# Graph layer with neighbour max aggregation, then masked attention with ELU

A Trainium2 kernel in raw Bass, and a series of changes to it. Each change is traced through the code, then its result is given.

At the sizes run, N is 4096 and D is 128, so T = 32 tiles of 128 nodes form NG = 8 groups of GR = 4. Per tile, the Scalar and Tensor engines turn the adjacency into masks and keys, the Vector engine picks up to 40 neighbours, the Pool gathers their normalised rows into one half of `G`, and the Vector engine takes their maximum and adds it to `x_sb`. Each finished group is normalised and projected, and its attention blocks are formed by `weigh` on the Vector engine, `multiply` on the Tensor engine into PSUM, and `add_up` into `attended`; `divide` and `finish` then apply the quotient, ELU and residual. Counting semaphores order the engines, and `dve.drain()` orders dependent work inside the Vector queue. A branch on `redo` recomputes the result by a slower path when the short lists or denominators are not good enough.

## The inputs

The reference program's inputs, by name, type and shape:

~~~text
x: float32 [4096, 128]
adj: int32 [4096, 4096]
L1_gnn_W: float32 [128, 128]
L1_gnn_a: float32 [256, 1]
~~~

## The kernel

This version passes the check below. Parts that the changes do not touch are left out, as marked.

~~~python
from contextlib import ExitStack
import concourse.bass as bass
from concourse import mybir
from concourse.alu_op_type import AluOpType as ALU
F32 = mybir.dt.float32
BF16 = mybir.dt.bfloat16
FP8 = mybir.dt.float8e4
U8 = mybir.dt.uint8
I32 = mybir.dt.int32
U32 = mybir.dt.uint32
ACT = mybir.ActivationFunctionType
X = mybir.AxisListType.X
P = 128
TOP = 8
SLOTS = 40
OFTEN = SLOTS - TOP
SURE = 8
GR = 4
EPS = 1e-5
ALPHA = 0.2
REST = 1.0 - ALPHA
NEG_FILL = -9000000000000000.0
SLACK = 1.001
LEAST_DEN = 1e-18
MOST_DEN = 1e30
def gnn_layers(nc, x, adj, W, a, out):
    N, D = x.shape
    T = N // P
    NG = T // GR
    GP = GR * P
    CAND = T * TOP
    KC = 512 // P
    NK = T // KC
    TB = 1024 // P
    NT = T // TB
    D1 = D + 1
    XC = 4
    XT = T // XC
    AHEAD = GR * NG
    LUMP = (NG + 1) // 2
    ctx = ExitStack()
    with ctx:
        def sb(name, shape, dt=F32):
            return ctx.enter_context(nc.sbuf_tensor(name, shape, dt))
        def ps(name, shape, dt=F32):
            return ctx.enter_context(nc.psum_tensor(name, shape, dt))
        def sem(name):
            return ctx.enter_context(nc.semaphore(name))
        h_rows = nc.dram_tensor("h_rows", [N, D], F32, kind="Internal").ap()
        maskT_rows = nc.dram_tensor("maskT_rows", [T, P, T, P], U8, kind="Internal").ap()
        adj_t = sb("adj_t", [P, 2, N], I32)
        x_sb = sb("x_sb", [P, T, D])
        G = sb("G", [P, 2, SLOTS, D])
# ... lines 54 to 59 left out
        M = blocks[:, GR * GP:].bitcast(U8).rearrange("p (b n i q) -> p b n i q", b=2, n=LUMP, i=GR)
# ... lines 61 to 63 left out
        mask_bytes = masks[:, N // 2:].bitcast(U8).rearrange("p (b t i) -> p b t i", b=2, t=T)
        assert GR * GP * 4 + 2 * LUMP * GR * GP <= blocks[:].free_nbytes()
        cand = sb("cand", [P, CAND])
        nbrs = sb("nbrs", [P, SLOTS])
# ... lines 68 to 77 left out
        redo = sb("redo", [1, 1], I32)
        nbr_row = sb("nbr_row", [P, D])
        more_row = sb("more_row", [P, D])
        stats = sb("stats", [P, XT, 6])
        mv = sb("mv", [P, T, 2])
        rstd = sb("rstd", [P, T])
        shift = sb("shift", [P, T])
        h2 = sb("h2", [P, GR, D])
        h2T_g = sb("h2T_g", [P, GP])
        WhT_g = sb("WhT_g", [P, GP])
        lam = sb("lam", [P, T])
        g_col = sb("g_col", [P, T])
        ident = sb("ident", [P, P])
        ident_b = sb("ident_b", [P, P], BF16)
        down_b = sb("down_b", [P, P], BF16)
        seg_b = sb("seg_b", [P, T, P], BF16)
        ones = sb("ones", [P, P])
        W_sb = sb("W_sb", [D, D])
        WT_sb = sb("WT_sb", [D, D])
        a_sb = sb("a_sb", [D, 2])
        a1_all = sb("a1_all", [D, P])
        a2_all = sb("a2_all", [D, P])
        Wa = sb("Wa", [D, 2])
        bound = sb("bound", [P, 2])
        r_bias = sb("r_bias", [P, 1])
        g_bias = sb("g_bias", [P, 1])
        s_col = sb("s_col", [P, T])
        neg_max = sb("neg_max", [P, 2])
        den = sb("den", [P, 2])
        rden = sb("rden", [P, T])
        hp = sb("hp", [P, D])
        hm = sb("hm", [P, D])
        he = sb("he", [P, D])
        res = sb("res", [P, 2, D])
        G0 = G[:, 0, 0:T, :]
        G1 = G[:, 1, 0:T, :]
        key = masks[:]
        nbr_max = attended[:].rearrange("p t d -> p (t d)")[:, 0:N].rearrange("p (t d) -> p t d", t=T)
        Wh = Whg[:].rearrange("p t d -> p (t d)")[:, 0:N].rearrange("p (t d) -> p t d", t=T)
        h2T = key
        WhT = adj_t[:, 1].bitcast(F32)
        p_T = [ps(f"p_T{i}", [P, 1024], BF16) for i in range(2)]
        p_key = [ps(f"p_key{i}", [P, 512]) for i in range(2)]
        p_att = [ps(f"p_att{i}", [P, 512]) for i in range(2)]
        p_grp = ps("p_grp", [P, 512])
        p_small = ps("p_small", [P, 512])
        x_in = [sem(f"x_in{c}") for c in range(XC)]
        w_in = sem("w_in")
        consts = sem("consts")
        WT_ready = sem("WT_ready")
        WT_copied = sem("WT_copied")
        Wa_ready = sem("Wa_ready")
        Wa_sq = sem("Wa_sq")
        norm_ready = sem("norm_ready")
        bound_ready = sem("bound_ready")
        bias_ready = sem("bias_ready")
        var_ready = sem("var_ready")
        std_ready = sem("std_ready")
        h_ready = sem("h_ready")
        h_stored = sem("h_stored")
        adj_in = [sem(f"adj_in{b}") for b in range(2)]
        sign_ready = sem("sign_ready")
        T_ready = sem("T_ready")
        T_copied = sem("T_copied")
        mask_stored = [sem(f"mask_stored{b}") for b in range(2)]
        key_ready = sem("key_ready")
        key_used = sem("key_used")
        passed = sem("passed")
        act_passed = sem("act_passed")
        pe_passed = sem("pe_passed")
        sp_passed = sem("sp_passed")
        slots_known = sem("slots_known")
        degT_ready = sem("degT_ready")
        lists_ready = sem("lists_ready")
        zeroed = sem("zeroed")
        turn = sem("turn")
        gathered = [sem(f"gathered{b}") for b in range(2)]
# ... lines 155 to 199 left out
        CH = N // T
        def lump(g, q):
            if q == 0:
                return 0, (g + 1) // 2, g * g, (g * g + 1) // 2
            if q == 1:
                return (g + 1) // 2, g // 2 + 1, g * g + (g + 1) // 2, ((g + 1) * (g + 1) + 1) // 2
            if q == 2:
                return 0, g // 2, g * g + g + 1, (g * g + g) // 2
            return g // 2, (g + 1) // 2, g * g + g + 1 + g // 2, ((g + 1) * (g + 2)) // 2
        def due(g, q):
            if q == GR - 1:
                return g, 0
            return None if isinstance(g, int) and g == 0 else (g - 1, q + 1)
        def group_of(g, q, d):
            return (d, g) if q < 2 else (g, d)
        def part(eng, g, q, lo, hi, body):
            first, n, number, _ = lump(g, q)
            if isinstance(g, int):
                for k in range(lo, min(hi, n)):
                    body(first + k, number + k, k)
                return
            most = lump(NG - 2 if q == 0 else NG - 3, q)[1]
            if lo >= most:
                return
# ... lines 224 to 229 left out
        def over_groups(eng, step):
            for q in range(GR):
                step(0, q)
            with eng.Fori(1, NG - 1) as g:
                for q in range(GR):
                    step(g, q)
        def in_range(t):
            return t if isinstance(t, int) else nc.s_assert_within(
                t, 0, T - 1, skip_runtime_bounds_check_because="inside unless_last for the last group")
        def unless_last(eng, g, body):
            if isinstance(g, int):
                body()
            else:
                with eng.If(g < NG - 2):
                    body()
        FIRST_LAST = lump(NG - 2, 1)[2]
        def pair_of(n):
            return (p_att, p_key)[(n - FIRST_LAST) % 2]
        def elu_pos(b):
            return G[:, b, 0:GR, :]
        def elu_neg(b):
            return G[:, b, GR:2 * GR, :]
        def elu_e(b):
            return G[:, b, 2 * GR:3 * GR, :]
        def elu_out(b):
            return G[:, b, 3 * GR:4 * GR, :]
        @block.sync
        def _(sp):
# ... lines 258 to 267 left out
            def load_adj(t, q):
                sp.wait_ge(sign_ready, t + 1)
                sp.dma_start(adj_t[:, q % 2], adj_tiles[in_range(t + 2)]).then_inc(adj_in[q % 2], 16)
            def store_mask(t, q):
                sp.wait_ge(T_copied, NT * (t + 1))
                sp.sem_inc(sp_passed, 1)
                sp.dma_start(maskT_rows[t], mask_bytes[:, q % 2]).then_inc(mask_stored[q % 2], 16)
            def load_lump(g, q):
                if q == 0:
                    for k in range(2):
                        sp.wait_ge(mask_stored[k], 16 * (GR // 2) * (g + 1))
                if isinstance(g, int) and lump(g, q)[1] == 0:
                    return
                b = q % 2
                def one(d, n, k):
                    I, J = group_of(g, q, d)
                    sp.dma_start(M[:, b, k] if isinstance(k, int) else M[:, b, bass.ds(k, 1)].rearrange("p n i q -> p (n i) q"),
                                 maskT_rows.rearrange("(I i) p (J j) r -> I J p i (j r)", i=GR, j=GR)[I, J])\
                        .then_inc(M_in[b], 16)
                read = ((g * (2 * g - 1) + 1) // 2, g * g, g * g + (g + 1) // 2, g * g + g + 1)[q]
                sp.wait_ge(w_ready, AHEAD + GR * read)
                sp.sem_inc(sp_passed, 1)
                part(sp, g, q, 0, LUMP, one)
            def step(g, q):
                t = GR * (g + 1) + q
                if q < 2:
                    load_adj(t, q)
                else:
                    unless_last(sp, g, lambda: load_adj(t, q))
                if not (q < 2 and isinstance(g, int) and g == 0):
                    load_lump(*((g - 1, q + 2) if q < 2 else (g, q - 2)))
                store_mask(t, q)
# ... lines 300 to 303 left out
            def store_out(g, b):
                sp.wait_ge(out_ready, g + 1)
                sp.dma_start(out_groups[g], elu_out(b)).then_inc(out_stored[b], 16)
# ... lines 307 to 341 left out
        def _(pool):
            pool.memset(ones[:], 1.0).then_inc(consts, 1)
            pool.iota(down_b[:], [[0, P]], base=P, channel_multiplier=-1,
                      allow_small_or_imprecise_dtypes=True).then_inc(consts, 1)
            pool.wait_ge(consts, 2)
            for m, src in ((ident_b, ones), (ident, ones), (down_b, down_b)):
                pool.affine_select(out=m[:], in_=src[:], compare_op=ALU.is_equal, fill=0.0,
                                   base=0, pattern=[[-1, P]], channel_multiplier=1).then_inc(consts, 1)
            pool.iota(seg_b[:], [[-P, T], [0, P]], base=N - P, channel_multiplier=0,
                      allow_small_or_imprecise_dtypes=True).then_inc(consts, 1)
            pool.wait_ge(consts, 6)
            pool.affine_select(out=seg_b[:], in_=seg_b[:], compare_op=ALU.is_equal, fill=0.0,
                               base=0, pattern=[[0, T], [-1, P]], channel_multiplier=1).then_inc(consts, 1)
            pool.memset(G[:], 0.0).then_inc(consts, 1)
            pool.memset(attended[:], 0.0).then_inc(consts, 1)
            pool.wait_ge(consts, 9)
            pool.wait_ge(h_stored, 16 * XC)
            def gather(b, k):
                pool.indirect_dma_start(
                    G[:, b, k, :], None, h_rows, bass.IndirectOffsetOnAxis(ap=idx[:, b, k:k + 1], axis=0),
                    bounds_check=N - 1, oob_is_err=False).then_inc(gathered[b], 16)
            def gather_while(b, k, n):
                with pool.If(n > k):
                    gather(b, k)
                    if k + 1 < SLOTS:
                        gather_while(b, k + 1, n)
            with pool.Fori(0, T // 2) as i:
                for b in range(2):
                    pool.wait_ge(lists_ready, 2 * i + b + 1)
                    pool.wait_ge(zeroed, 2 * i + b + 1)
                    pool.sem_inc(turn, 1)
                    n = pool.value_load(n_slots[0:1, b:b + 1], min_val=0, max_val=SLOTS)
                    for k in range(SURE):
# ... lines 375 to 377 left out
        def _(act):
            def wait(s, value):
                act.wait_ge(s, value)
                act.sem_inc(act_passed, 1)
            def mask(t, b, turn2):
                act.wait_ge(adj_in[b], 16 * (turn2 + 1))
                if not (isinstance(t, int) and t == 0):
                    act.wait_ge(T_ready, NT * t)
                act.activation(sign, adj_t[:, b], ACT.Sign, accum_out=sign_sum[:, b:b + 1]).then_inc(sign_ready, 1)
                if not (isinstance(t, int) and t < 2):
                    act.wait_ge(mask_stored[b], 16 * turn2)
                    act.wait_ge(key_ready, NK * (t - 1))
                for k in range(NT):
                    wait(T_ready, NT * t + k + 1)
                    act.activation(maskT[:, b, k * TB:(k + 1) * TB, :], p_T[k % 2][:], ACT.Relu, saturate=False).then_inc(T_copied, 1)
            def zero(t, b):
                act.wait_ge(reduced, t - 1)
                act.memzero(G[:, b]).then_inc(zeroed, 1)
            def norm(g):
                act.wait_ge(var_ready, g + 2)
                act.activation(rstd[:, 0:GR], rstd[:, 0:GR], ACT.Sqrt).then_inc(std_ready, 1)
                act.wait_ge(shift_ready, g + 2)
                for q in range(GR):
                    last = act.activation(h2[:, q, :], x_sb[:, bass.ds(GR * g + q, 1), :].rearrange("p t d -> p (t d)"),
                                          ACT.Relu, bias=shift[:, q:q + 1], scale=rstd[:, q:q + 1])
                last.then_inc(h2_ready, 1)
            def copy_group(g):
                act.wait_ge(grp_mm, 4 * g + 1)
                act.activation(h2T_g[:], p_grp[:], ACT.Copy).then_inc(grp_copied, 1)
                act.wait_ge(grp_mm, 4 * g + 2)
                act.activation(WhT_g[:], p_grp[:], ACT.Copy).then_inc(grp_copied, 1)
            def weigh_group(g):
                tiles = bass.ds(GR * g, GR)
                act.wait_ge(grp_mm, 4 * g + 3)
                act.activation(r_all[:, bass.ds(GP * g, GP)], p_grp[:], ACT.Exp, bias=r_bias[:], scale=REST)
                act.activation(lam[:, tiles], p_small[:, P:P + GR], ACT.Exp, bias=r_bias[:], scale=-REST)
                act.activation(g_col[:, tiles], p_small[:, P:P + GR], ACT.Exp, bias=g_bias[:]).then_inc(grp_copied, 1)
                wait(grp_mm, 4 * g + 4)
                act.drain()
                for q in range(GR):
                    t = bass.ds(GR * g + q, 1)
                    act.activation(Whg[:, t, 0:D].rearrange("p t d -> p (t d)"), p_grp[:, q * P:(q + 1) * P], ACT.Copy,
                                   scale=g_col[:, t])
                act.activation(Whg[:, tiles, D:D1].rearrange("p t o -> p (t o)"), g_col[:, tiles], ACT.Copy).then_inc(grp_copied, 1)
            act.sem_inc(zeroed, 2)
            mask(0, 0, 0)
            act.wait_ge(var_ready, 1)
            act.activation(rstd[:], rstd[:], ACT.Sqrt).then_inc(std_ready, 1)
            act.wait_ge(shift_ready, 1)
            for t in range(T):
                last = act.activation(h_sb[:, t, :], x_sb[:, t, :], ACT.Relu, bias=shift[:, t:t + 1], scale=rstd[:, t:t + 1])
                if (t + 1) % XT == 0:
                    last.then_inc(h_ready, 1)
            mask(1, 1, 0)
            act.wait_ge(WT_ready, 1)
            act.activation(WT_sb[:], p_grp[:, 0:D], ACT.Copy).then_inc(WT_copied, 1)
            act.wait_ge(norm_ready, 1)
            act.activation(bound[:], p_small[:, 0:2], ACT.Sqrt, scale=float(D)).then_inc(bound_ready, 1)
            act.wait_ge(lists_ready, 1)
            for q in range(2, GR):
                mask(q, q % 2, q // 2)
                zero(q, q % 2)
            act.wait_ge(bias_ready, 1)
            def step(g, q):
                t = GR * (g + 1) + q
                mask(t, q % 2, 2 * (g + 1) + q // 2)
                if q == 3:
                    weigh_group(g)
                zero(t, q % 2)
                if q == 1:
                    norm(g)
                if q == 2:
                    copy_group(g)
# ... lines 451 to 483 left out
        def _(pe):
            def transposes(t):
                pe.wait_ge(sign_ready, t + 1)
                for k in range(NT):
                    if not (isinstance(t, int) and NT * t + k < 2):
                        pe.wait_ge(T_copied, NT * t + k - 1)
                    for s in range(TB):
                        j = k * TB + s
                        last = pe.transpose(p_T[k % 2][:, s * P:(s + 1) * P], sign[:, j * P:(j + 1) * P], ident_b[:])
                    last.then_inc(T_ready, 1)
            def keys(t, b):
                for c in range(NK):
                    pe.wait_ge(T_copied, NT * t + c * KC // TB + 1)
                    if not (isinstance(t, int) and NK * t + c < 2):
                        pe.wait_ge(key_used, NK * t + c - 1)
                    pe.sem_inc(pe_passed, 1)
                    for s in range(KC):
                        one, seg = maskT[:, b, c * KC + s, :], p_key[c % 2][:, s * P:(s + 1) * P]
                        pe.matmul(seg, one, down_b[:], start=True, stop=False)
                        last = pe.matmul(seg, one, seg_b[:, c * KC + s, :], start=False, stop=True)
                    last.then_inc(key_ready, 1)
            def turn_degree(t, b):
                if not (isinstance(t, int) and t == 0):
                    pe.wait_ge(slots_known, t)
                pe.matmul(p_small[0:1, 0:P], sign_sum[:, b:b + 1], ident[:], start=True, stop=True).then_inc(degT_ready, 1)
            def turn_h2(g):
                pe.wait_ge(h2_ready, g + 1)
                if not (isinstance(g, int) and g == 0):
                    pe.wait_ge(grp_copied, 4 * g)
                for q in range(GR):
                    last = pe.transpose(p_grp[:, q * P:(q + 1) * P], h2[:, q, :], ident[:])
                last.then_inc(grp_mm, 1)
            def make_WhT(g):
                pe.wait_ge(grp_copied, 4 * g + 1)
                pe.matmul(p_grp[:], W_sb[:], h2T_g[:], start=True, stop=True).then_inc(grp_mm, 1)
            def make_s_and_t(g, t):
                pe.wait_ge(grp_copied, 4 * g + 2)
                pe.wait_ge(slots_known, t + 1)
                for q in range(GR):
                    pe.matmul(p_small[:, P + q:P + q + 1], WhT_g[:, q * P:(q + 1) * P], a_sb[:, 1:2], start=True, stop=True)
                pe.matmul(p_grp[:], a1_all[:], WhT_g[:], start=True, stop=True).then_inc(grp_mm, 1)
            def make_Wh(g):
                pe.wait_ge(grp_copied, 4 * g + 3)
                for q in range(GR):
                    last = pe.matmul(p_grp[:, q * P:(q + 1) * P], h2T_g[:, q * P:(q + 1) * P], W_sb[:], start=True, stop=True)
                last.then_inc(grp_mm, 1)
            def multiply(g, q, d, n, banks, added):
                I, J = group_of(g, q, d)
                pe.wait_ge(att_added, added)
                for j in range(GR):
                    pe.wait_ge(w_ready, AHEAD + GR * n + j + 1)
                    for i in range(GR):
                        last = pe.matmul(banks[i // 2][:, i % 2 * D1:(i % 2 + 1) * D1], weights[:, j, i * P:(i + 1) * P],
                                         Whg[:, bass.ds(GR * J + j, 1), :].rearrange("p t d -> p (t d)"),
                                         start=(j == 0 and i % 2 == 0), stop=(j == GR - 1 and i % 2 == 1),
                                         skip_group_check=True)
                    last.then_inc(w_used, 1)
            def attend(g, q, k):
                if k == 0:
                    pe.wait_ge(grp_copied, 4 * g + 4)
                part(pe, g, q, k, k + 1, lambda d, n, k: multiply(g, q, d, n, p_att, n + 1))
            def attend_last(g, q):
                pe.wait_ge(grp_copied, 4 * g + 4)
                first, blocks, number, _ = lump(g, q)
                for k in range(blocks):
                    n = number + k
                    multiply(g, q, first + k, n, pair_of(n), n + 1 if n == FIRST_LAST else n)
                    if (g, q) == (NG - 2, 3):
                        if k == 0:
                            make_WhT(NG - 1)
                        elif k == 1:
                            make_s_and_t(NG - 1, T - 1)
                        elif k == 2:
                            make_Wh(NG - 1)
            pe.wait_ge(consts, 4)
            transposes(0)
            turn_degree(0, 0)
            pe.wait_ge(consts, 7)
            for q in range(GR):
                keys(q, q % 2)
                if q == 1:
                    pe.wait_ge(w_in, 48)
                    pe.transpose(p_grp[:, 0:D], W_sb[:], ident[:]).then_inc(WT_ready, 1)
                    pe.wait_ge(WT_copied, 1)
                    pe.wait_ge(slots_known, 2)
                    pe.matmul(p_small[:, 0:2], WT_sb[:], a_sb[:], start=True, stop=True).then_inc(Wa_ready, 1)
                    pe.wait_ge(Wa_sq, 1)
                    pe.matmul(p_small[:, 0:2], ones[:], Wa[:], start=True, stop=True).then_inc(norm_ready, 1)
                    pe.wait_ge(bound_ready, 1)
                transposes(q + 1)
                turn_degree(q + 1, (q + 1) % 2)
            def step(g, q):
                t = GR * (g + 1) + q
                now = due(g, q)
                def next_tile():
                    transposes(t + 1)
                    if q != 2:
                        turn_degree(t + 1, (q + 1) % 2)
                keys(t, q % 2)
                if q == 2:
                    turn_h2(g)
                if now:
                    attend(*now, 0)
                if q == 2:
                    make_WhT(g)
                if now:
                    attend(*now, 1)
                if q == GR - 1:
                    unless_last(pe, g, next_tile)
                else:
                    next_tile()
                if q == 2:
                    make_s_and_t(g, t)
                if now:
                    attend(*now, 2)
                if q == 2:
                    make_Wh(g)
                    pe.wait_ge(grp_copied, 4 * g + 3)
                    turn_degree(t + 1, (q + 1) % 2)
            over_groups(pe, step)
            attend_last(NG - 2, 1)
            attend_last(NG - 2, 2)
            turn_h2(NG - 1)
            assert lump(NG - 2, 3)[1] >= 3
            attend_last(NG - 2, 3)
            for q in range(GR):
                attend_last(NG - 1, q)
            pe.wait_ge(lost_ready, 1)
            pe.matmul(p_small[0:1, 0:1], lost_row[:, 0:1], ones[:, 0:1], start=True, stop=True).then_inc(lost_sum, 1)
            pe.wait_ge(redo_known, 1)
            with pe.If(pe.value_load(redo[0:1, 0:1], min_val=0, max_val=1)):
                pe.wait_ge(h2_all, 1)
                for g in range(T // 4):
                    if g >= 2:
                        pe.wait_ge(hT_copied, g - 1)
                    for q in range(4):
                        last = pe.transpose(p_key[g % 2][:, q * P:(q + 1) * P], h_sb[:, 4 * g + q, :], ident[:])
                    last.then_inc(hT_ready, 1)
                for g in range(T // 4):
                    pe.wait_ge(hT_copied, g + 1)
                    if g:
                        pe.wait_ge(W_copied, 4 * g)
                    else:
                        pe.wait_ge(hT_copied, T // 4)
                    pe.matmul(p_att[0][:], W_sb[:], h2T[:, g * 512:(g + 1) * 512], start=True, stop=True).then_inc(W_mm, 1)
                    for q in range(4):
                        last = pe.matmul(p_att[1][:, q * P:(q + 1) * P], h2T[:, (4 * g + q) * P:(4 * g + q + 1) * P], W_sb[:],
                                         start=True, stop=True)
                    last.then_inc(W_mm, 1)
                    pe.wait_ge(W_copied, 4 * g + 1)
# ... lines 634 to 662 left out
        def _(dve):
            V = nc.vector
            def then(ins):
                dve.drain()
                return ins
            def wait(s, value):
                dve.wait_ge(s, value)
                dve.sem_inc(passed, 1)
            then(V.memset(landed_i[:], 0))
            dve.sem_inc(w_used, GR)
            dve.sem_inc(w_ready, AHEAD)
            dve.sem_inc(att_added, 1)
            def moments(t, q):
                tile = x_sb[:, bass.ds(t, 1), :].rearrange("p t d -> p (t d)")
                then(V.bn_stats(stats[:, 0, :], tile))
                V.bn_aggr(mv[:, q, :], stats[:, 0, :])
            def variance(tiles):
                dve.drain()
                return V.tensor_scalar(rstd[:, tiles], mv[:, tiles, 1:2].rearrange("p t o -> p (t o)"), EPS, None, ALU.add)
            def scale_and_shift(tiles):
                then(V.reciprocal(rstd[:, tiles], rstd[:, tiles]))
                return V.scalar_tensor_tensor(shift[:, tiles], mv[:, tiles, 0:1].rearrange("p t o -> p (t o)"), -1.0,
                                              rstd[:, tiles], ALU.mult, ALU.mult)
            for c in range(XC):
                dve.wait_ge(x_in[c], 16)
                for t in range(XT):
                    V.bn_stats(stats[:, t, :], x_sb[:, c * XT + t, :])
                dve.drain()
                for t in range(XT):
                    V.bn_aggr(mv[:, c * XT + t, :], stats[:, t, :])
                dve.drain()
            variance(slice(0, T)).then_inc(var_ready, 1)
            def count(t, b):
                dve.wait_ge(degT_ready, t + 1)
                V.tensor_scalar(deg_junk[:], p_small[0:1, 0:P], float(SLOTS), None, ALU.min, ALU.max,
                                accum_out=deg_max[:]).then_inc(slots_known, 1)
                dve.drain()
                then(V.tensor_scalar(deg_max[:], deg_max[:], float(SURE), None, ALU.max))
                V.tensor_copy(n_slots[:, b:b + 1], deg_max[:])
                then(V.scalar_tensor_tensor(landed_i[:, b:b + 1], deg_max[:], 16.0, landed_i[:, b:b + 1], ALU.mult, ALU.add))
            def find(t, b):
                for c in range(NK):
                    wait(key_ready, NK * t + c + 1)
                    for s in range(KC):
                        j = c * KC + s
                        last = V.max(cand[:, j * TOP:(j + 1) * TOP], p_key[c % 2][:, s * P:(s + 1) * P])
                    last.then_inc(key_used, 1)
            def take(r):
                then(V.max(nbrs[:, r * TOP:(r + 1) * TOP], cand[:]))
            def drop(r):
                then(V.match_replace(cand[:], nbrs[:, r * TOP:(r + 1) * TOP], cand[:], 0.0))
            def begin_lists(t):
                dve.drain()
                V.tensor_reduce(lost[:, 0, bass.ds(t, 1)], cand[:].rearrange("p (s k) -> p s k", k=TOP)[:, :, TOP - 1], axis=X, op=ALU.max)
                V.memset(nbrs[:, OFTEN:], 0.0)
                for r in range(2):
                    take(r)
                    drop(r)
            def end_lists(t, b):
# ... lines 722 to 730 left out
                V.tensor_scalar(idx[:, b], nbrs[:], -1.0, float(N), ALU.mult, ALU.add)
                dve.drain()
                V.scalar_tensor_tensor(lost[:, 1, bass.ds(t, 1)], sign_sum[:, b:b + 1], degree[:], nbrs[:, SLOTS - 1:SLOTS],
                                       ALU.not_equal, ALU.max).then_inc(lists_ready, 1)
            def reduce(t, b):
                tile = x_sb[:, bass.ds(t, 1), :].rearrange("p t d -> p (t d)")
                landed = dve.value_load(landed_i[0:1, b:b + 1], min_val=16, max_val=16 * SLOTS * T)
                n = dve.value_load(n_slots[0:1, b:b + 1], min_val=SURE, max_val=SLOTS)
                dve.wait_ge(gathered[b], landed)
                V.tensor_reduce(nbr_row[:], G[:, b, 0:OFTEN].rearrange("p k d -> p d k"), axis=X, op=ALU.max)
                with dve.If(n > OFTEN):
                    then(V.tensor_reduce(more_row[:], G[:, b, OFTEN:].rearrange("p k d -> p d k"), axis=X, op=ALU.max))
                    V.tensor_tensor(nbr_row[:], nbr_row[:], more_row[:], ALU.max)
                dve.drain()
                dve.sem_inc(reduced, 1)
                V.tensor_tensor(tile, tile, nbr_row[:], ALU.add)
            def attend_in(g, q):
                wait(grp_copied, 4 * g + 4)
                wait(M_in[q % 2], 16 * lump(g, q)[3])
            def weigh(g, q, d, n, k):
                I, J = group_of(g, q, d)
                r = r_all[:, bass.ds(GP * I, GP)].rearrange("p (i r) -> p i r", i=GR)
                for j in range(GR):
                    dve.wait_ge(w_used, GR * n + j + 1)
                    mask = (M[:, q % 2, k, :, j * P:(j + 1) * P] if isinstance(k, int) else
                            M[:, q % 2, bass.ds(k, 1), :, j * P:(j + 1) * P].rearrange("p n i q -> p (n i) q"))
                    V.scalar_tensor_tensor(weights[:, j, :].rearrange("p (i r) -> p i r", i=GR), r,
                                           lam[:, bass.ds(GR * J + j, 1)], mask, ALU.max, ALU.mult).then_inc(w_ready, 1)
            def add_up(g, q, d, n, banks=p_att):
                I, J = group_of(g, q, d)
                dve.wait_ge(w_used, GR * n + 2 * GR)
                for h in range(2):
                    rows_h = attended[:, bass.ds(GR * I + 2 * h, 2), :].rearrange("p t d -> p (t d)")
                    last = V.tensor_tensor(rows_h, rows_h, banks[h][:, 0:2 * D1], ALU.add)
                last.then_inc(att_added, 1)
            def weigh_one(now, k):
                if now:
                    part(dve, *now, k, k + 1, lambda d, n, k: weigh(*now, d, n, k))
            def add_one(now, k):
                if now:
                    part(dve, *now, k, k + 1, lambda d, n, k: add_up(*now, d, n))
            count(0, 0)
            find(0, 0)
            dve.wait_ge(std_ready, 1)
            scale_and_shift(slice(0, T)).then_inc(shift_ready, 1)
            begin_lists(0)
            end_lists(0, 0)
            dve.wait_ge(w_in, 48)
            dve.wait_ge(consts, 1)
            V.tensor_scalar(a1_all[:], ones[:], a_sb[:, 0:1], None, ALU.mult)
            V.tensor_scalar(a2_all[:], ones[:], a_sb[:, 1:2], None, ALU.mult)
            for q in range(1, GR):
                count(q, q % 2)
                find(q, q % 2)
                begin_lists(q)
                end_lists(q, q % 2)
                if q == 1:
                    dve.wait_ge(Wa_ready, 1)
                    then(V.tensor_copy(bound[:], p_small[:, 0:2]))
                    V.tensor_tensor(Wa[:], bound[:], bound[:], ALU.mult).then_inc(Wa_sq, 1)
                    dve.wait_ge(bound_ready, 1)
                    then(V.tensor_scalar(g_bias[:], bound[:, 1:2], -SLACK, None, ALU.mult))
                    then(V.tensor_tensor(r_bias[:], bound[:, 0:1], bound[:, 1:2], ALU.max))
                    V.tensor_scalar(r_bias[:], r_bias[:], -REST * SLACK, None, ALU.mult).then_inc(bias_ready, 1)
                    dve.wait_ge(h_ready, XC)
                reduce(q - 1, (q - 1) % 2)
                dve.drain()
                moments(q - 1, q - 1)
            dve.wait_ge(consts, 9)
            def step(g, q):
                t = GR * (g + 1) + q
                now = due(g, q)
                if now and isinstance(now[0], int) and lump(*now)[1] == 0:
                    now = None
                if q == 1:
                    wait(std_ready, g + 2)
                    scale_and_shift(slice(0, GR)).then_inc(shift_ready, 1)
                count(t, q % 2)
                if now and q < GR - 1:
                    attend_in(*now)
                    weigh_one(now, 0)
                find(t, q % 2)
                if now and q == GR - 1:
                    attend_in(*now)
                    weigh_one(now, 0)
                begin_lists(t)
                add_one(now, 0)
                weigh_one(now, 1)
                end_lists(t, q % 2)
                add_one(now, 1)
                weigh_one(now, 2)
                reduce(t - 1, (q + 1) % 2)
                add_one(now, 2)
                dve.drain()
                moments(t - 1, (q - 1) % GR)
                if q == 0:
                    variance(slice(0, GR)).then_inc(var_ready, 1)
            over_groups(dve, step)
            def attend_last(lumps, after=None):
                def add_last(g, q, d, n):
                    add_up(g, q, d, n, pair_of(n))
                    dve.drain()
                    if after and q < 2:
                        after(d)
                before = None
                for g, q in lumps:
                    attend_in(g, q)
                    first, blocks, number, _ = lump(g, q)
                    for k in range(blocks):
                        weigh(g, q, first + k, number + k, k)
                        if before:
                            add_last(*before)
                        before = (g, q, first + k, number + k)
                add_last(*before)
            attend_last([(NG - 2, 1)])
            reduce(T - 1, 1)
            dve.drain()
            moments(T - 1, GR - 1)
            variance(slice(0, GR)).then_inc(var_ready, 1)
            dve.wait_ge(std_ready, NG + 1)
            scale_and_shift(slice(0, GR)).then_inc(shift_ready, 1)
            attend_last([(NG - 2, 2), (NG - 2, 3)])
            def divide(I):
                b = I % 2
                tiles = slice(GR * I, GR * (I + 1))
                then(V.tensor_scalar(rden[:, tiles], attended[:, tiles, D:D1].rearrange("p t o -> p (t o)"), LEAST_DEN, None, ALU.max))
                then(V.reciprocal(rden[:, tiles], rden[:, tiles]))
                if I >= 2:
                    dve.wait_ge(out_stored[b], 16 * (I // 2))
                then(V.tensor_tensor(elu_pos(b), attended[:, tiles, 0:D], rden[:, tiles].unsqueeze(2).to_broadcast([P, GR, D]), ALU.mult))
                V.tensor_scalar(elu_neg(b), elu_pos(b), 0.0, None, ALU.min).then_inc(elu_in, 1)
                then(V.scalar_tensor_tensor(elu_pos(b), elu_pos(b), 0.0, x_sb[:, tiles, :], ALU.max, ALU.add))
            def finish(I):
                b = I % 2
                dve.wait_ge(elu_exp, I + 1)
                V.scalar_tensor_tensor(elu_out(b), elu_e(b), -1.0, elu_pos(b), ALU.add, ALU.add).then_inc(out_ready, 1)
            def after(I):
                if I < NG - 1:
                    divide(I)
                if 0 < I:
                    finish(I - 1)
            attend_last([(NG - 1, q) for q in range(GR)], after)
            dve.drain()
            divide(NG - 1)
            dens = attended[:, :, D:D1].rearrange("p t o -> p (t o)")
            V.tensor_scalar(rden[:], dens, LEAST_DEN, None, ALU.is_ge)
            V.tensor_scalar(lam[:], dens, MOST_DEN, None, ALU.is_le)
            dve.drain()
            then(V.tensor_tensor(rden[:], rden[:], lam[:], ALU.mult))
            then(V.tensor_reduce(lost_row[:, 1:2], rden[:], axis=X, op=ALU.add))
            then(V.tensor_reduce(lost_row[:, 0:1], lost[:].rearrange("p k t -> p (k t)"), axis=X, op=ALU.max))
            then(V.tensor_scalar(lost_row[:, 1:2], lost_row[:, 1:2], float(T), None, ALU.not_equal))
# ... lines 883 to 887 left out
            with dve.If(dve.value_load(redo[0:1, 0:1], min_val=0, max_val=1)):
                dve.sem_inc(back_tile, 1)
                dve.sem_inc(back_used, 2)
                with dve.Fori(0, T) as t:
                    acc = nbr_max[:, bass.ds(t, 1), :].rearrange("p t d -> p (t d)")
                    dve.wait_ge(back_adj, 16 * (t + 1))
                    V.tensor_scalar(key, adj_t[:, 0], 0, None, ALU.not_equal).then_inc(back_tile, 1)
                    V.tensor_scalar(acc, ones[:], 0.0, None, ALU.mult)
                    dve.drain()
                    with dve.Fori(0, CH // 2) as c:
                        for b in range(2):
                            dve.wait_ge(back_h[b], t * (16 * CH // 2) + 16 * c + 16)
                            for r in range(T):
                                j = (2 * c + b) * T + r
                                then(V.scalar_tensor_tensor(acc, G[:, b, r, :], key[:, bass.ds(j, 1)], acc, ALU.mult, ALU.max))
                            dve.sem_inc(back_used, 1)
                dve.wait_ge(x_again, 16 * XC)
                then(V.tensor_tensor(x_sb[:], x_sb[:], nbr_max, ALU.add))
                for c in range(XC):
                    for t in range(XT):
                        V.bn_stats(stats[:, t, :], x_sb[:, c * XT + t, :])
                    dve.drain()
                    for t in range(XT):
                        V.bn_aggr(mv[:, c * XT + t, :], stats[:, t, :])
                    dve.drain()
                variance(slice(0, T)).then_inc(var2_ready, 1)
                dve.wait_ge(std2_ready, 1)
                then(scale_and_shift(slice(0, T)))
                with dve.Fori(0, T) as t:
                    V.tensor_scalar(h_sb[:, bass.ds(t, 1), :], x_sb[:, bass.ds(t, 1), :], rstd[:, bass.ds(t, 1)],
                                    shift[:, bass.ds(t, 1)], ALU.mult, ALU.add)
                dve.drain()
                V.tensor_scalar(h_sb, h_sb, 0.0, None, ALU.max).then_inc(h2_all, 1)
                dve.wait_ge(W_copied, T)
                def attend_row(i, b, first):
# ... lines 923 to 926 left out
                    Z = G0.rearrange("p k d -> p (k d)")
                    F = G1.rearrange("p k d -> p (k d)")
# ... lines 929 to 933 left out
                    dve.wait_ge(av_ready, t + 1)
                    then(V.reciprocal(rden[:, b:b + 1], den[:, b:b + 1]))
                    then(V.tensor_scalar(hp[:], p_att[b][:, 0:D], rden[:, b:b + 1], None, ALU.mult))
                    V.tensor_scalar(hm[:], hp[:], 0.0, None, ALU.min).then_inc(hm_ready, 1)
                    if not first:
# ... lines 939 to 948 left out
_INS = ["x", "adj", "L1_gnn_W", "L1_gnn_a"]
def kernel(**inputs):
# ... lines 951 to 956 left out
    for name in _INS:
        arr = np.ascontiguousarray(inputs[name])
        arrays[f"in_{name}"] = arr
        args.append(nc.dram_tensor(f"in_{name}", arr.shape, mb.dt.from_np(arr.dtype), kind="ExternalInput").ap())
    shape = inputs["x"].shape
    out = nc.dram_tensor("out", shape, mb.dt.float32, kind="ExternalOutput").ap()
# ... lines 963 to 966 left out
~~~

## The check

Each version is built for the chip and then run in the instruction-level simulator with its race detector on. The run must end, and the outputs must be finite and agree with the reference within bounds. A version can fail by a data race (a PSUM bank conflict among them), a semaphore race, a deadlock, NaN or inf, wrong values, a read of memory that it has not written, or a refusal by the build. The simulator fills memory that was never written with NaN and refuses most reads of bytes that still belong to an earlier tile.

## Change 1, to the kernel above

~~~diff
--- before.py
+++ after.py
@@ -419,7 +419,6 @@
                     act.activation(Whg[:, t, 0:D].rearrange("p t d -> p (t d)"), p_grp[:, q * P:(q + 1) * P], ACT.Copy,
                                    scale=g_col[:, t])
                 act.activation(Whg[:, tiles, D:D1].rearrange("p t o -> p (t o)"), g_col[:, tiles], ACT.Copy).then_inc(grp_copied, 1)
-            act.sem_inc(zeroed, 2)
             mask(0, 0, 0)
             act.wait_ge(var_ready, 1)
             act.activation(rstd[:], rstd[:], ACT.Sqrt).then_inc(std_ready, 1)
~~~

The change removes act.sem_inc(zeroed, 2), so zeroed now rises only through the act.memzero calls in zero(t, b). Two things are to be checked: whether the Pool waits on zeroed for the first two tiles can be met before any increment of reduced, and whether each later wait on zeroed still stands for the memzero of the G half that is about to be gathered into.

The Pool's first trip does `pool.wait_ge(zeroed, 2 * i + b + 1)` with i = b = 0, so it needs `zeroed` at 1. The remaining source is `act.memzero(G[:, b]).then_inc(zeroed, 1)`, and the first such call is `zero(2, 0)`, which first does `act.wait_ge(reduced, t - 1)`, a wait for 1. `reduced` rises in `reduce(0, 0)` on the Vector engine, after `dve.wait_ge(gathered[b], landed)`. There `landed` is 16 times a count of at least SURE = 8, so `gathered[0]` must climb from 0 to 128 or more. Those increments belong to gathers behind the Pool's wait. The circle is closed: Pool waits for Scalar with `zeroed` at 0, Scalar for Vector with `reduced` at 0, Vector for Pool with `gathered[0]` at 0.

The later waits lose their meaning as well. `zero(t, b)` now brings `zeroed` to t - 1, so the wait of t + 1 for tile t stands for `zero(t + 2)`, which itself needs `reduce(t)`. The first tile already stops all three engines.

Verdict: it deadlocks.

Result: the version deadlocked.

~~~text
DeadlockException: Deadlock detected!
simulate(): machine quiescent with 7 timeline(s) still parked — deadlock:
  Core 0: DVE waits for PL, PL waits for ACT, ACT waits for DVE.
  The program has branches, so an instruction said to be still to come may never run.
  Core 0: DVE is stuck at I-5530 (TensorReduce, kernel.py:739): gathered0 (Sem135) is 0 and must be >= 432. PL I-547 (DMACopy, kernel.py:360) would add 16, but comes 5 instructions after I-535, where PL is stuck; 39 more instructions would add to it.
  Core 0: PL is stuck at I-535 (EventSemaphore, just before kernel.py:373): zeroed (Sem133) is 0 and must be >= 1. ACT I-1146 (Activation, kernel.py:395) would add 1, but ACT is stuck at it; 9 more instructions would add to it.
[cut]
~~~

## Change 2, to the kernel above

~~~diff
--- before.py
+++ after.py
@@ -796,7 +796,7 @@
                 reduce(q - 1, (q - 1) % 2)
                 dve.drain()
                 moments(q - 1, q - 1)
-            dve.wait_ge(consts, 9)
+            dve.wait_ge(consts, 8)
             def step(g, q):
                 t = GR * (g + 1) + q
                 now = due(g, q)
~~~

The Vector engine's wait on consts before over_groups(dve, step) asks for 8 instead of 9. Two things are to be checked: whether pool.memset(attended[:], 0.0) is ordered before the first add_up that reads attended, and whether the gathers behind the gathered waits in the preceding reduce calls are all issued after pool.wait_ge(consts, 9).

`consts` rises nine times on the Pool: `ones`, the `down_b` iota, three `affine_select` calls, two instructions for `seg_b`, the memset of `G`, and `pool.memset(attended[:], 0.0)`. A wait for 8 alone does not cover the ninth. The Pool itself does `pool.wait_ge(consts, 9)`, and the Trainium skill's GPSIMD Engine Reference says an instruction completes only when all eight cores are done and its writes have landed. `add_up` is first called inside `over_groups(dve, step)`: `due(0, 3)` gives lump (0, 0) with 0 blocks, and block 0 belongs to lump (0, 1) one step later. All of that follows `reduce(0, 0)`.

`gather`, which carries `.then_inc(gathered[b], 16)`, is defined and called below `pool.wait_ge(consts, 9)`. `reduce(0, 0)`, `reduce(1, 1)` and `reduce(2, 0)` each wait for `landed`, at least 16·8 = 128, so each wait needs real gathers. Once the first is met, all nine increments have happened. The chain memset, `consts`, gather, `gathered`, Vector engine therefore orders `attended`, and the wait for 8 is already satisfied.

Verdict: it passes the check.

Result: the version passed the check.

## Change 3, to the kernel above

~~~diff
--- before.py
+++ after.py
@@ -548,13 +548,14 @@
                 for k in range(blocks):
                     n = number + k
                     multiply(g, q, first + k, n, pair_of(n), n + 1 if n == FIRST_LAST else n)
-                    if (g, q) == (NG - 2, 3):
-                        if k == 0:
-                            make_WhT(NG - 1)
-                        elif k == 1:
-                            make_s_and_t(NG - 1, T - 1)
-                        elif k == 2:
-                            make_Wh(NG - 1)
+                    if (g, q, k) == (NG - 2, 2, 0):
+                        turn_h2(NG - 1)
+                    elif (g, q, k) == (NG - 2, 2, 1):
+                        make_WhT(NG - 1)
+                    elif (g, q, k) == (NG - 2, 2, 2):
+                        make_s_and_t(NG - 1, T - 1)
+                    elif (g, q, k) == (NG - 2, 3, 0):
+                        make_Wh(NG - 1)
             pe.wait_ge(consts, 4)
             transposes(0)
             turn_degree(0, 0)
@@ -602,9 +603,8 @@
                     turn_degree(t + 1, (q + 1) % 2)
             over_groups(pe, step)
             attend_last(NG - 2, 1)
+            assert lump(NG - 2, 2)[1] >= 3
             attend_last(NG - 2, 2)
-            turn_h2(NG - 1)
-            assert lump(NG - 2, 3)[1] >= 3
             attend_last(NG - 2, 3)
             for q in range(GR):
                 attend_last(NG - 1, q)
~~~

The Tensor engine's turn_h2, make_WhT, make_s_and_t and make_Wh for group NG - 1 move earlier, after each block of lump (NG - 2, 2) and after the first block of (NG - 2, 3). Two things are to be checked: whether their waits on h2_ready and grp_copied can be met without any later multiply, and whether the block counts from lump let each call be issued exactly once.

`turn_h2(7)` waits for `h2_ready` at 8 and `grp_copied` at 28. The second was already required by `attend_last(NG - 2, 1)`, with 4·6 + 4 = 28. For the first, `norm(7)` needs `var_ready` and `shift_ready` at 9, and the Vector engine gives both before its own `attend_last([(NG - 2, 2), (NG - 2, 3)])`. Multiply 43, which precedes the call, needs weights issued after that. From there `grp_mm` and `grp_copied` alternate: 29, 30, 31, 32. `copy_group` and `weigh_group` wait only on `grp_mm`, and `make_s_and_t` also wants `slots_known` at 32, reached by `count(31)` in the main steps. No later multiply is needed. The four calls write `p_grp` and `p_small`, while these multiplies write `p_att` and `p_key`. `weigh_group(7)` fills tiles 28 to 31, and lump 6 uses groups up to 6.

`lump(6, 2)` and `lump(6, 3)` each have 3 blocks, so k takes 0, 1, 2 in each. The keys (6, 2, 0), (6, 2, 1), (6, 2, 2) and (6, 3, 0) each occur once, in the required order, and the new assert reads 3 >= 3.

Verdict: it passes the check.

Result: the version passed the check.
